# A change to a kernel

A Trainium2 kernel in raw Bass. Each change is traced through the code before it is run; then its result is given, and at the end why.

## The inputs

From the reference program:

~~~python
kernel_name = 'mk_decoder_postln_d2_seqx_r8_d99d10'
~~~

The reference program's inputs, by name, type and shape:

~~~text
x: float32 [64, 128, 128]
ctx_1024: float32 [64, 77, 128]
fside_BxSxS2_0: float32 [64, 128, 77]
mask_BxSxS2_ik1: int32 [64, 128, 77]
L0_attn_fw_Win: float32 [128, 512]
L0_attn_fw_convw: float32 [256, 4]
L0_attn_fw_convb: float32 [256]
L0_attn_fw_Wx: float32 [256, 40]
L0_attn_fw_Wdt: float32 [8, 256]
L0_attn_fw_bdt: float32 [256]
L0_attn_fw_Alog: float32 [256, 16]
L0_attn_fw_D: float32 [256]
L0_attn_fw_Wout: float32 [256, 128]
L0_attn_bw_Win: float32 [128, 512]
L0_attn_bw_convw: float32 [256, 4]
L0_attn_bw_convb: float32 [256]
L0_attn_bw_Wx: float32 [256, 40]
L0_attn_bw_Wdt: float32 [8, 256]
L0_attn_bw_bdt: float32 [256]
L0_attn_bw_Alog: float32 [256, 16]
L0_attn_bw_D: float32 [256]
L0_attn_bw_Wout: float32 [256, 128]
L0_attn_fwn_w: float32 [128]
L0_attn_fwn_b: float32 [128]
L0_attn_fin_w: float32 [128]
L0_attn_fin_b: float32 [128]
L0_attn_ff_W1: float32 [128, 256]
L0_attn_ff_b1: float32 [256]
L0_attn_ff_W2: float32 [256, 128]
L0_attn_ff_b2: float32 [128]
L0_xattn_wq_k: float32 [128, 128]
L0_xattn_wq_b: float32 [128]
L0_xattn_wk_k: float32 [128, 128]
L0_xattn_wk_b: float32 [128]
L0_xattn_wv_k: float32 [128, 128]
L0_xattn_wv_b: float32 [128]
L0_xattn_wo_k: float32 [128, 128]
L0_xattn_wo_b: float32 [128]
L0_ffn_ln1_g: float32 [128]
L0_ffn_ln1_b: float32 [128]
L0_ffn_ln2_g: float32 [128]
L0_ffn_ln2_b: float32 [128]
L0_ffn_wq: float32 [128, 128]
L0_ffn_bq: float32 [128]
L0_ffn_wk: float32 [128, 128]
L0_ffn_bk: float32 [128]
L0_ffn_wv: float32 [128, 128]
L0_ffn_bv: float32 [128]
L0_ffn_wo: float32 [128, 128]
L0_ffn_bo: float32 [128]
L0_ffn_gate_w: float32 [128, 8]
L0_ffn_gate_b: float32 [8]
L0_ffn_w1: float32 [8, 128, 512]
L0_ffn_b1: float32 [8, 512]
L0_ffn_w2: float32 [8, 512, 128]
L0_ffn_b2: float32 [8, 128]
L1_attn_Wq: float32 [128, 128]
L1_attn_Wk: float32 [128, 128]
L1_attn_Wv: float32 [128, 128]
L1_attn_Wo: float32 [128, 128]
L1_attn_qn_w: float32 [8]
L1_attn_kn_w: float32 [8]
L1_xattn_wq_w: float32 [128, 128]
L1_xattn_wq_b: float32 [128]
L1_xattn_wk_w: float32 [128, 128]
L1_xattn_wk_b: float32 [128]
L1_xattn_wv_w: float32 [128, 128]
L1_xattn_wv_b: float32 [128]
L1_xattn_wo_w: float32 [128, 128]
L1_xattn_wo_b: float32 [128]
L1_ffn_clip_x: float32 [1]
L1_ffn_clip_down: float32 [1]
L1_ffn_w_gate: float32 [352, 128]
L1_ffn_w_up: float32 [352, 128]
L1_ffn_w_down: float32 [128, 352]
~~~

## The kernel

This version passes the check below. Parts that the changes do not touch are left out, as marked.

~~~python
from contextlib import ExitStack
import numpy as np
import concourse.bass as bass
from concourse import mybir
F32 = mybir.dt.float32
BF16 = mybir.dt.bfloat16
I32 = mybir.dt.int32
ALU = mybir.AluOpType
ACT = mybir.ActivationFunctionType
AX = mybir.AxisListType
P = 128
B, S, D = 64, 128, 128
S2 = 77
H, DH = 16, 8
GB = 4
NG = B // GB
GT = GB * S
EPS = 1e-5
MASK = (125.0, 61.0 * 2 ** 17, 9.0 * 2 ** 9)
class Count:
    def __init__(self, sem, per):
        self.sem, self.per = sem, per
    def at(self, t, j=0):
        v = t * self.per + j
        return max(v, 0) if isinstance(v, int) else v
class Chain:
    def __init__(self, sem):
        self.sem, self.base, self.n = sem, 0, 0
# ... lines 29 to 49 left out
def attention(nc, const, banks, tag, x_in, x_out, wq, wk, wv, wo, scale, bq=None, bk=None, bv=None, bo=None,
              ctx=None, mask=None, gate=None, ln=None, rms=None, normed=True):
    sk = S if ctx is None else S2
    kt = GB * sk
# ... lines 54 to 56 left out
    VW = H // 2 * VC
# ... lines 58 to 60 left out
    half_pow = const["half_pow"]
    norm_at = (-8, -7)
    if rms:
        slot = {"x": -8, "qt": -7, "kt": -6, "qn": -3, "kn": -2, "v": 3}
        later = {"v": 1, "high": 0, "middle": 1, "squares": 0, "root": 1, "norm": 2}
    elif ln is not None:
# ... lines 67 to 72 left out
    nu = {u: n for n, u in enumerate(uses)}
    Q, K = ("qn", "kn") if rms else ("q", "k")
# ... lines 75 to 79 left out
    with ExitStack() as st:
        def sb(name, shape, dt=F32):
            return st.enter_context(nc.sbuf_tensor(f"{tag}_{name}", shape, dt))
        def sem(name, per=1):
            return Count(nc.alloc_semaphore(f"{tag}_{name}"), per)
# ... lines 85 to 87 left out
        bqk = sb("bqk", [P, 2])
        bvb = sb("bvb", [P, D])
        bob = sb("bob", [P, D])
        lnw = sb("lnw", [P, 2, D])
# ... lines 92 to 97 left out
        gp = sb("gp", [P, 2, GB, S2]) if gate is not None else None
        xn = sb("xn", [P, GB, D]) if ln is not None else None
# ... lines 100 to 104 left out
        qtok = sb("qtok", [P, 2, GB, D]) if rms else None
        sq = sb("sq", [P, 2, GB * D]) if rms else None
        ms = sb("ms", [P, 3, 2, GB * H]) if rms else None
        eps = sb("eps", [P, 1]) if rms else None
        Qs = sb("Qs", [P, 2, H, GT], BF16)
        Ks = sb("Ks", [P, 2, H, kt], BF16)
        vS = sb("vS", [P, 2, GB, D])
        vB = sb("vB", [P, 2, H, VT])
        sm = sb("sm", [P, 2, H, S2]) if mask is not None else None
        den = sb("den", [P, 8, H]) if gate is not None else None
        nm = sb("nm", [P, 2, 3, H])
        nmp = sb("nmp", [P, 2, PARTS, H], BF16)
        nmT = sb("nmT", [P, 2, S], BF16)
        pT = sb("pT", [P, 2, H, S])
        ou = sb("ou", [P, 2, S])
        rden = sb("rden", [P, H])
        on = sb("on", [P, D])
        oT = sb("oT", [P, S])
        r = sb("r", [P, 2, D])
        stat = sb("stat", [P, 2, 8])
# ... lines 125 to 131 stand in the diff
        s_ps = sem("parts_stored", 16 * (PARTS + 1)); s_stk = [sem(f"stack_loaded{l}", 16 * (PARTS + 1)) for l in range(2)]
        s_ln = sem("front_var", 1); s_lp = sem("front_pow", 1); s_xn = sem("front_norm", 1)
        s_neg = sem("neg_ready"); s_sq = sem("squares", 2); s_ms = sem("sums_of_squares", 2); s_rt = sem("roots"); s_qn = sem("qk_normed", 2)
        s_S = sem("scores", 4); s_Sf = sem("scores_used", 4); s_nmp = sem("max_parts"); s_T = sem("max_transposed")
# ... lines 136 to 141 left out
        s_xb = sem("residual_biased"); s_store = sem("stored"); s_bq = sem("q_bias_scaled"); s_dve = nc.alloc_semaphore(f"{tag}_dve_done")
        s_pool = nc.alloc_semaphore(f"{tag}_pool_chain")
        s_step = nc.alloc_semaphore(f"{tag}_passed")
        s_use = s_st if gate is None else s_S
        s_read = s_Sf if gate is None else s_e
# ... lines 147 to 152 stand in the diff
        o_g = x_out.rearrange("(g b) t d -> g t b d", b=GB)
        def columns(t, half, u, lo, n):
            c = 2 * half + u
            return t[:, 4 * c:4 * c + 4, u * VC + lo:u * VC + lo + n]
        def heads(t):
# ... lines 158 to 181 stand in the diff
                sp.dma_start(xp[:, par], x_g[g]).then_inc(s_xp.sem, 16)
                if ctx is not None:
                    sp.dma_start(cx[0:S2], ctx.rearrange("(g b) t d -> g t b d", b=GB)[g]).then_inc(s_xp.sem, 16)
                if mask is not None:
                    sp.dma_start(mi[:], mask.rearrange("(g b) t d -> g t b d", b=GB)[g]).then_inc(s_xp.sem, 16)
            def load_gate(g, par):
                if gate is not None:
                    sp.wait_ge(s_pg.sem, s_pg.at((g - 1) * GB))
                    sp.sem_inc(s_step, 1)
                    sp.dma_start(gp[:, par], gate.rearrange("(g b) t d -> g t b d", b=GB)[g]).then_inc(s_gp[par].sem, 16)
            def save_parts(g, par):
# ... lines 193 to 196 left out
                sp.wait_ge(s_lo.sem, s_lo.at(g, 2))
                at = 0
                for part, times in enumerate(K_TIMES):
# ... lines 200 to 205 stand in the diff
                sp.wait_ge(s_ps.sem, s_ps.at(g + 1))
                sp.wait_ge(s_use.sem, s_use.at((g - 1) * GB))
                at = 0
                for parts in K_TIMES:
                    fill(Qs[at * DH:(at + parts) * DH, par], dram_q[par, 0:parts])
                    at += parts
                fill(Ks[0:ROWS, par], dram_k[par])
            def residual(g, par):
                sp.wait_ge(s_store.sem, s_store.at((g - 1) * 16))
                sp.sem_inc(s_step, 1)
                sp.dma_start(xr[:, par], x_g[g]).then_inc(s_xr[par].sem, 16)
# ... lines 217 to 220 left out
            def turn(i, first=False, last=False):
                for l in range(2):
# ... lines 223 to 228 left out
                        store(g - 2, l)
                    if not (last and l):
                        load_gate(g + 1, 1 - l)
# ... lines 232 to 237 stand in the diff
            sp.wait_ge(s_zero.sem, NZ)
            fill_stack(0, 0)
            turn(0, first=True)
            with sp.Fori(1, TURNS - 1) as i:
                turn(i)
            turn(TURNS - 1, last=True)
            for l in range(2):
                store(NG - 2 + l, l)
# ... lines 246 to 252 stand in the diff
                ins.then_inc(s_pb.sem, 1)
            def prep(u, g, par):
                use(g, u)
                if u == "x":
                    if ln is not None:
                        pe.wait_ge(s_xn.sem, s_xn.at(g + 1))
                    else:
                        pe.wait_ge(s_xp.sem, (g + 1) * 16 * LOADS)
                    for b in range(GB):
                        src = xn[:, b, :] if ln is not None else xp[:, par, b, :]
# ... lines 263 to 279 left out
                if u == "v":
                    for b in range(GB):
                        ins = pe.matmul(bankP[0:sk, b * D:(b + 1) * D], cT[:, b * sk:(b + 1) * sk], w[:, 2, :],
                                        start=True, stop=True)
                done(ins)
            def scores(i, lb, c):
# ... lines 286 to 291 left out
                if mask is not None:
                    o = bankS[c % 2][:, 0:4 * sk].rearrange("p (h k) -> p h k", h=4)
                    for part in range(2):
                        pe.matmul(o, hide[:, part, :], hidden[:, l, q, :].unsqueeze(1).to_broadcast([P, 4, S2]),
                                  start=(part == 0), stop=False)
                for h in range(4):
                    hh = 4 * c + h
                    ins = pe.matmul(bankS[c % 2][:, h * sk:(h + 1) * sk], Qs[:, l, hh, q * S:(q + 1) * S],
                                    Ks[:, l, hh, q * sk:(q + 1) * sk], start=(mask is None), stop=(mask is None or h == 3))
                ins.then_inc(s_S.sem, 1)
            def turn_max(b, lb):
# ... lines 303 to 305 left out
                pe.transpose(bankMb[0:PARTS * H, 0:S], nmp[:, lb % 2].rearrange("p a h -> p (a h)"),
                             identb[:]).then_inc(s_T.sem, 1)
            def shifted(b, lb, c):
# ... lines 309 to 311 left out
                for h in range(4):
                    hh = 4 * c + h
                    o = bankT[c % 2][0:sk, h * S:(h + 1) * S]
                    pe.matmul(o, Ks[:, l, hh, q * sk:(q + 1) * sk], Qs[:, l, hh, q * S:(q + 1) * S],
                              start=True, stop=False)
                    ins = pe.matmul(o, sel[:, hh, 0:sk], nmT[:, lb % 2, :], start=False, stop=True)
                ins.then_inc(s_st.sem, 1)
            def turn_weights(b, lb, c):
                pe.wait_ge(s_pg.sem, s_pg.at(b, c + 1))
                pe.wait_ge(s_ev.sem, s_ev.at(b, c + 1 - 2))
                for h in range(4):
                    ins = pe.transpose(bankT[c % 2][0:sk, h * S:(h + 1) * S], sm[:, lb % 2, 4 * c + h, :], ident[:])
                ins.then_inc(s_tw.sem, 1)
            def values(b, lb, c):
# ... lines 326 to 328 left out
                if gate is not None:
# ... lines 330 to 333 left out
                for j in range(4):
                    ins = pe.matmul(bankO[j * VT:(j + 1) * VT, half * S:(half + 1) * S], vB[:, lb % 2, 4 * c + j, :],
                                    pT[:, lb % 2, 4 * c + j, :], start=(c % 2 == 0), stop=(c % 2 == 1))
# ... lines 337 to 347 left out
            def out(b):
                pe.wait_ge(s_oT.sem, s_oT.at(b + 1))
                pe.wait_ge(s_r.sem, s_r.at(b))
                if gate is None:
                    pe.wait_ge(s_nmT.sem, s_nmT.at(min(b + 4, B) if isinstance(b, int) else b + 4))
                pe.matmul(bankM[:, 0:D], oT[:], w[:, 3, :], start=True, stop=True).then_inc(s_y.sem, 1)
            def step(i, lb, c, live):
# ... lines 355 to 357 left out
                if gate is not None:
# ... lines 359 to 382 left out
                    for c in range(4):
                        step(i, lb, c, lambda k: not (first and lb < k))
                        slots(i, lb, c, last)
            for g in range(2):
# ... lines 387 to 392 stand in the diff
            turn(0, first=True)
            with pe.Fori(1, TURNS - 1) as i:
                turn(i)
            turn(TURNS - 1, last=True)
            for k in range(TAIL):
                for c in range(4):
# ... lines 399 to 408 stand in the diff
            def prep(u, g, par):
                if u == "x":
                    evac(g, "x", xT[:], bankP[:])
                if u == "c":
# ... lines 413 to 420 left out
                if u in ("q", "k", "qn", "kn"):
                    t = 0 if u[0] == "q" else 1
                    n, bias = ((GT, bq), (kt, bk))[t]
                    act.wait_ge(s_lo.sem, s_lo.at(g - 1, t + 1))
                    k = {"scale": scale} if t == 0 else {}
                    if rms:
                        k = {"scale": bqk[:, t:t + 1]}
                    elif bias is not None:
                        k["bias"] = bqk[:, t:t + 1]
                    evac(g, u, qf[:, t, 0:n], bankP[:, 0:n], **k)
            def root(g):
                act.wait_ge(s_ms.sem, s_ms.at(g + 1))
                act.wait_ge(s_qn.sem, s_qn.at(g))
                act.activation(ms[:, 1], ms[:, 0], ACT.Sqrt, scale=1.0 / DH, bias=eps[:]).then_inc(s_rt.sem, 1)
            def exp(b, lm, c):
# ... lines 436 to 438 left out
                src = bankT[c % 2][0:sk, :]
                act.activation(pT[0:sk, p, 4 * c:4 * c + 4, :].rearrange("p h t -> p (h t)"), src, ACT.Exp).then_inc(s_e.sem, 1)
# ... lines 441 to 450 left out
            def step(i, lb, c, live):
                b = 8 * i + lb
                if c == 0 and live(3):
                    act.wait_ge(s_pv.sem, s_pv.at(b - 3 + 1))
                    act.wait_ge(s_ot.sem, s_ot.at(b - 3))
                    act.activation(ou[:].rearrange("p a t -> p (a t)"), bankO[:, 0:2 * S], ACT.Copy).then_inc(s_ou.sem, 1)
                if gate is not None:
# ... lines 458 to 466 left out
                if c == 0 and live(4):
                    act.wait_ge(s_o2.sem, s_o2.at(b - 4 + 1))
                    act.wait_ge(s_y.sem, s_y.at(b - 4))
                    act.activation(oT[:], bankY[:, 0:S], ACT.Copy).then_inc(s_oT.sem, 1)
            def slots(i, lb, c, last):
# ... lines 472 to 475 left out
                if rms:
                    now, g, par = due(slot["kt"] + later["root"], 4 * (lb % GB) + c, i, lb // GB, last)
                    if now:
                        root(g)
            def turn(i, first=False, last=False):
                for lb in range(8):
# ... lines 482 to 493 stand in the diff
            turn(TURNS - 1, last=True)
            for k in range(TAIL):
                for c in range(4):
# ... lines 497 to 509 stand in the diff
                for b in range(GB):
                    ins = v.bn_stats(lst[:, b, 0:6], xp[:, par, b, :])
                ins.then_inc(ch.sem, 1)
                v.wait_ge(ch.sem, ch.next())
# ... lines 514 to 520 left out
            def front_norm(v, ch, g, par):
# ... lines 522 to 528 left out
                v.tensor_tensor(xn[:], xn[:], lnw[:, 0, :].unsqueeze(1).to_broadcast([P, GB, D]), ALU.mult).then_inc(ch.sem, 1)
                v.wait_ge(ch.sem, ch.next())
                v.sem_inc(s_xpfree.sem, 1)
                v.tensor_tensor(xn[:], xn[:], lnw[:, 1, :].unsqueeze(1).to_broadcast([P, GB, D]), ALU.add).then_inc(s_xn.sem, 1)
            def masks(v, ch, g, par):
                v.wait_ge(s_xp.sem, (g + 1) * 16 * LOADS)
                v.wait_ge(s_S.sem, s_S.at((g - 1) * GB))
                v.tensor_scalar(hidden[:, par], mi[:], 1.0, -MASK[0], ALU.subtract, ALU.mult).then_inc(s_neg.sem, 1)
            def squares(v, ch, g, t):
                v.wait_ge(s_sq.sem, s_sq.at(g, t + 1))
                v.wait_ge(s_rt.sem, s_rt.at(g))
                v.tensor_reduce(ms[:, 0, t, :].rearrange("p (b h) -> p b h", h=H),
                                sq[:, t, :].rearrange("p (b d h) -> p b h d", d=DH, h=H), AX.X, ALU.add).then_inc(s_ms.sem, 1)
            def rms_norm(v, ch, g):
# ... lines 543 to 545 left out
                for t in range(2):
                    v.wait_ge(s_pf.sem, s_pf.at(g, nu["qt" if t == 0 else "kt"] + 1))
                    q4 = qtok[:, t].rearrange("p b (d h) -> p b d h", d=DH)
                    v.tensor_tensor(q4, q4, ms[:, 2, t, :].rearrange("p (b h) -> p b h", h=H).unsqueeze(2).to_broadcast([P, GB, DH, H]), ALU.mult).then_inc(s_qn.sem, 1)
# ... lines 550 to 558 left out
            def value_rows(v, ch, g, par):
                v.wait_ge(s_pb.sem, s_pb.at(g, nu["v"] + 1))
                v.wait_ge(s_vb.sem, s_vb.at((g - 1) * GB))
                src = bankP[0:sk, :].rearrange("p (b d) -> p b d", b=GB)
                if bv is not None:
                    ins = v.tensor_tensor(vS[0:sk, par], src, bvb[0:sk, :].unsqueeze(1).to_broadcast([sk, GB, D]), ALU.add)
                else:
                    ins = v.tensor_copy(vS[0:sk, par], src)
                ins.then_inc(s_pf.sem, 1)
            work = [(slot["v"] + later["v"], value_rows), (part_slot[0] + later["high"], lambda v, ch, g, par: high(v, ch, g, 0)),
# ... lines 569 to 571 left out
            if ln is not None:
                work += [(norm_at[0], front_stats), (norm_at[1], front_norm)]
            if mask is not None:
                work += [(1, masks)]
            if rms:
# ... lines 577 to 580 left out
            def maximum(v, ch, b, lb, c):
                l, q, p = lb // GB, lb % GB, lb % 2
                v.wait_ge(s_S.sem, s_S.at(b, c + 1))
                if c == 0 and gate is None:
                    v.wait_ge(s_T.sem, s_T.at(b - 1))
                src = bankS[c % 2][:, 0:4 * sk].rearrange("p (h k) -> p h k", h=4)
# ... lines 587 to 598 left out
            def maxima_rows(v, ch, b, lm):
                v.wait_ge(s_T.sem, s_T.at(b + 1))
                v.wait_ge(s_st.sem, s_st.at(b - 1))
                v.tensor_copy(nmT[0:PARTS * H, lm % 2, :], bankMb[0:PARTS * H, 0:S]).then_inc(s_nmT.sem, 1)
            def weights_copied(v, ch, b, lm, c):
                v.wait_ge(s_tw.sem, s_tw.at(b, c + 1))
                v.wait_ge(s_pv.sem, s_pv.at(b - 2, c + 1))
                v.tensor_copy(pT[0:sk, lm % 2, 4 * c:4 * c + 4, :].rearrange("p h t -> p (h t)"), bankT[c % 2][0:sk, :]).then_inc(s_ev.sem, 1)
            def weighted(v, ch, b, lm):
# ... lines 608 to 610 left out
                if gate is not None:
                    v.wait_ge(s_e.sem, s_e.at(b + 1))
                v.reciprocal(rden[:], o[:, :, DH] if gate is None else den[:, lm, :].rearrange("p (a u j) -> p a j u", a=2, u=2)).then_inc(ch.sem, 1)
                v.wait_ge(ch.sem, ch.next())
                v.tensor_tensor(heads(on[:]), o[:, :, 0:DH], rden[:].unsqueeze(2).to_broadcast([P, H, DH]),
                                ALU.mult).then_inc(s_on.sem, 1)
            def add_residual(v, ch, b, lm, loaded, biased):
                v.wait_ge(s_y.sem, s_y.at(b + 1))
                if lm % GB == 0 and bo is None:
                    v.wait_ge(s_xr[lm // GB].sem, loaded)
                if lm % GB == 0 and bo is not None:
# ... lines 622 to 640 left out
            def step(v, ch, i, lb, c, live):
                b = 8 * i + lb
                if live(0):
                    maximum(v, ch, b, lb, c)
                    if c == 3 and gate is None:
                        split_maxima(v, ch, b, lb)
                if c == 0 and live(1) and gate is None:
                    maxima_rows(v, ch, b - 1, (lb - 1) % 8)
                if gate is not None:
# ... lines 650 to 658 left out
                    t, lm = i + (lb - 4) // 8, (lb - 4) % 8
                    add_residual(v, ch, b - 4, lm, (t + 1) * 16, 2 * t + lm // GB + 1)
            def prologue(v, ch):
# ... lines 662 to 668 stand in the diff
                    for c in range(4):
                        step(v, ch, i, lb, c, lambda k: not (first and lb < k))
                        for z, f in work:
                            now, g, par = due(z, 4 * (lb % GB) + c, i, lb // GB, last)
# ... lines 673 to 676 left out
                    for c in range(4):
                        step(v, ch, TURNS, k, c, lambda n: k < n)
            of_seq = (4 if gate is None else 1) + (2 if normed else 0)
            of_group = (4 if ln is not None else 0) + (1 if rms else 0)
# ... lines 681 to 688 stand in the diff
            n = 1
            if gate is None:
                for p in range(2):
                    for half in range(2):
# ... lines 693 to 695 left out
            if rms:
# ... lines 697 to 699 left out
            if mask is not None:
                for part in range(2):
                    pool.wait_ge(s_pool, n)
                    pool.memset(hide[:, part, :], 0.0).then_inc(s_pool, 1)
                    pool.wait_ge(s_pool, n + 1)
                    pool.affine_select(out=hide[:, part, :], in_=hide[:, part, :], compare_op=ALU.not_equal, fill=-MASK[1 + part], base=0,
                                       pattern=[[-1, P]], channel_multiplier=1).then_inc(s_pool, 1)
# ... lines 707 to 713 stand in the diff
                    pool.wait_ge(s_xn.sem, s_xn.at(g))
                    pool.tensor_tensor(lvar[:, 1, :], lvar[:, 0, :], half_pow[:, 0:GB], ALU.pow).then_inc(s_lp.sem, 1)
                else:
# ... lines 717 to 732 left out
            work = [(norm_at[0] + 1 if ln is not None else 2 if mask is not None else slot[turned] + 1, front),
# ... lines 734 to 736 left out
            def spread(i, b, lm):
# ... lines 738 to 743 left out
                src = vS[0:sk, l, q, :].rearrange("p (a j u d) -> p a u j d", a=2, u=2, d=DH)
                for half in range(2):
                    for u in range(2):
                        ins = pool.tensor_copy(columns(vB[0:sk, p], half, u, 0, DH), src[:, half, u])
                ins.then_inc(s_vb.sem, 1)
            def gated(b, lm, c, loaded):
# ... lines 750 to 753 left out
                pool.tensor_tensor(ws, ws, gp[:, lm // GB, lm % GB, :].unsqueeze(1).to_broadcast([P, 4, S2]), ALU.mult).then_inc(s_pg.sem, 1)
            def step(i, lb, c, live):
                b = 8 * i + lb
                if gate is not None:
# ... lines 758 to 761 left out
                if c == 1 and lb % GB == 0 and bo is not None and live(1):
                    t, l = (i, 0) if lb else (i - 1, 1)
                    pool.wait_ge(s_xr[l].sem, (t + 1) * 16)
                    pool.sem_inc(s_step, 1)
                    pool.tensor_tensor(xr[:, l], xr[:, l], bob[:].unsqueeze(1).to_broadcast([P, GB, D]), ALU.add).then_inc(s_xb.sem, 1)
                if c == 1 and live(1):
                    spread(i if lb else i - 1, b - 1, (lb - 1) % 8)
                if c == 0 and normed and live(5):
# ... lines 770 to 772 left out
                    pool.tensor_tensor(var[:, lm % 2, 1:2], var[:, lm % 2, 0:1], half_pow[:, 0:1], ALU.pow).then_inc(s_pw.sem, 1)
# ... lines 774 to 792 left out
def experts(nc, const, banks, x, x1, y, a):
    E, F = 8, 512
# ... lines 795 to 802 left out
    ident, half_pow = const["ident"], const["half_pow"]
    g_, b_, gw, gb, w1, b1, w2, b2 = [a["L0_ffn_" + n] for n in
                                      ("ln2_g", "ln2_b", "gate_w", "gate_b", "w1", "b1", "w2", "b2")]
    with ExitStack() as st:
        def sb(name, shape, dt=F32):
            return st.enter_context(nc.sbuf_tensor(f"moe_{name}", shape, dt))
        def sem(name, per=1):
            return Count(nc.alloc_semaphore(f"moe_{name}"), per)
# ... lines 811 to 818 left out
        lnw = sb("lnw", [P, 2])
# ... lines 820 to 852 left out
        s_wf = sem("front_weights"); s_w = sem("weights"); s_set = sem("setup"); s_pool = sem("pool_setup")
        s_x1 = [sem(f"x1_loaded{l}", 16) for l in range(2)]; s_x = [sem(f"x_loaded{l}", 16) for l in range(2)]
        s_zero = sem("rows_zeroed")
# ... lines 856 to 866 left out
        s_step = nc.alloc_semaphore("moe_passed")
        NW, NWF = 4 + E, 4
# ... lines 869 to 878 left out
        def _(sp):
            def load_w(dst, src):
                sp.dma_start(dst, src).then_inc(s_w.sem, 16)
# ... lines 882 to 892 left out
            sp.dma_start(gbs[:], gb.rearrange("(a e) -> a e", a=1).to_broadcast([P, E])).then_inc(s_wf.sem, 16)
            for n, t in enumerate((g_, b_)):
                sp.dma_start(lnw[:, n:n + 1], t.rearrange("(d a) -> d a", a=1)).then_inc(s_wf.sem, 16)
# ... lines 896 to 900 left out
            for z in range(GB):
                sp.dma_start(in_z[z], zero[:]).then_inc(s_zero.sem, 16)
            load_w(b1s[:], b1)
            load_w(b2s[:].rearrange("p e d -> p (e d)"), b2.rearrange("e d -> (e d)").rearrange("(a n) -> a n", a=1).to_broadcast([P, E * D]))
            for e in range(E):
                load_w(w1s[:, e, :], w1[e])
            for h in range(2):
                load_w(w2s[:, h * E // 2:(h + 1) * E // 2], w2[h * E // 2:(h + 1) * E // 2].rearrange("e (c f) d -> f e c d", f=P))
# ... lines 909 to 1018 left out
        def _(act):
            def normed(dst, src, g):
                for b in range(GB):
                    ins = act.activation(dst[:, b, 0:D], src[:, b, :], ACT.Identity, scale=scl[:, g, 0, b:b + 1], bias=scl[:, g, 1, b:b + 1])
# ... lines 1023 to 1037 left out
            def copied(g, l):
# ... lines 1039 to 1041 left out
                act.activation(hT[:, l, :], banks[l], ACT.Identity, scale=lnw[:, 0:1], bias=lnw[:, 1:2]).then_inc(s_hT.sem, 1)
# ... lines 1043 to 1052 left out
            def w2_copied(q, j):
# ... lines 1054 to 1057 left out
                act.activation(w2e[:, j].rearrange("p c d -> p (c d)"), w2s[:, e].rearrange("p c d -> p (c d)"), ACT.Copy).then_inc(s_w2.sem, 1)
# ... lines 1059 to 1070 left out
            act.wait_ge(s_w.sem, 16 * NW)
# ... lines 1072 to 1086 left out
        def _(dve):
# ... lines 1088 to 1106 left out
            def choose():
# ... lines 1108 to 1113 left out
                every = lambda t: t.unsqueeze(1).to_broadcast([P, TILES, E])
                each = lambda t: t.unsqueeze(2).to_broadcast([P, TILES, E])
# ... lines 1116 to 1122 left out
            def route():
# ... lines 1124 to 1133 left out
                count = upto[:, :, TILES - 1:TILES].to_broadcast([P, E, TILES])
                then(dve.tensor_tensor(place[:], count, full[:].unsqueeze(1).to_broadcast([P, E, TILES]), ALU.is_gt))
# ... lines 1136 to 1141 left out
                then(dve.tensor_tensor(place[:], place[:], used[:, 3, :].unsqueeze(2).to_broadcast([P, E, TILES]), ALU.add))
                then(dve.tensor_tensor(each(place[:]), each(place[:]), chosen, ALU.mult))
                then(dve.tensor_reduce(row[:].rearrange("p g b -> p (g b)"), all_experts(place[:]), AX.X, ALU.add))
                then(dve.tensor_tensor(of[:], used[0:1, 1, :].unsqueeze(1).to_broadcast([1, SORTED, E]),
                                       number[0:1, :].unsqueeze(2).to_broadcast([1, SORTED, E]), ALU.is_le))
# ... lines 1147 to 1155 left out
            def copied(q, l):
# ... lines 1157 to 1160 left out
                dve.tensor_scalar(hT[:, l, :], banks[l], lnw[:, 0:1], lnw[:, 1:2], ALU.mult, ALU.add).then_inc(s_hq.sem, 1)
# ... lines 1162 to 1217 left out
            dve.wait_ge(s_w.sem, 16 * NW)
# ... lines 1219 to 1231 left out
        def _(pool):
# ... lines 1233 to 1252 left out
            def powers(s_in, s_mid_, s_out, g, l):
                pool.wait_ge(s_in.sem, s_in.at(g + 1))
                pool.sem_inc(s_step, 1)
                pool.tensor_tensor(scl[:, g, 0, :], nv[:, l, 0, :], half_pow[:, 0:GB], ALU.pow).then_inc(s_mid_.sem, 1)
# ... lines 1257 to 1266 left out
            pool.wait_ge(s_zero.sem, 16 * GB)
# ... lines 1268 to 1299 left out
def mamba(nc, const, banks, x, y, a):
    DI, NS, RANK, CK, NC = 256, 16, 8, 4, 2
# ... lines 1302 to 1310 left out
    ident, half_pow = const["ident"], const["half_pow"]
# ... lines 1312 to 1334 left out
    def use(g, d, name):
        if isinstance(g, int):
# ... lines 1337 to 1358 left out
    def side(at, g, d, k):
        for what in at[d].get(k, []):
# ... lines 1361 to 1366 left out
            if not isinstance(g, int) or happens(g, d, kind):
                yield what
    with ExitStack() as st:
        def sb(name, shape, dt=F32):
            return st.enter_context(nc.sbuf_tensor(f"m_{name}", shape, dt))
        def sem(name, per=1):
            return Count(nc.alloc_semaphore(f"m_{name}"), per)
# ... lines 1374 to 1384 left out
        wo = sb("wo", [P, 2, NC, D])
# ... lines 1386 to 1417 left out
        s_w = sem("weights"); s_set = sem("setup"); s_A = sem("rates"); s_x = sem("x_loaded", 16)
# ... lines 1419 to 1421 left out
        s_u = sem("u"); s_tz = [sem(f"tanh_gate{c}") for c in range(NC)]; s_sz = sem("gate", 2); s_xd = sem("xd")
# ... lines 1423 to 1432 left out
        s_nrm = sem("normed"); s_yT = sem("sum_turned"); s_md = sem("relu", 2); s_ff = sem("ff_normed"); s_xr = [sem(f"residual_loaded{l}", 16) for l in range(2)]; s_o = sem("out")
        s_dve = nc.alloc_semaphore("m_dve_done"); s_pool = nc.alloc_semaphore("m_pool_setup")
        s_act = nc.alloc_semaphore("m_act_setup"); s_step = nc.alloc_semaphore("m_passed")
        NW = 2 * 12 + 6
# ... lines 1437 to 1449 left out
        def _(sp):
            def load_w(dst, src):
                sp.dma_start(dst, src).then_inc(s_w.sem, 16)
            def row(t, n):
                return t.rearrange("(a d) -> a d", a=1).to_broadcast([n, t.shape[0]])
            sp.dma_start(xg[:, 0], x_g[0]).then_inc(s_x.sem, 16)
            for d in range(2):
                W = lambda n: par_(pre[d] + n)
                load_w(win[:, d, :], W("Win"))
                load_w(convw[:, d * CK * DI:(d + 1) * CK * DI], row(W("convw").rearrange("c k -> (c k)"), P))
                load_w(cb[:, d, :], W("convb"))
                for lo, n, at in ((0, RANK, 0), (RANK, NS, BROW), (RANK + NS, NS, CROW)):
                    sp.wait_ge(s_set.sem, s_set.at(1))
                    load_w(wx[:, d, :, at:at + n], W("Wx").rearrange("(c p) j -> p c j", p=P)[:, :, lo:lo + n])
# ... lines 1464 to 1475 left out
            def spread_B(n, g, d):
# ... lines 1477 to 1481 left out
                sp.dma_start(Bb[:, d].rearrange("p s t -> p (s t)"),
                             Bd[d].rearrange("s t -> (s t)").rearrange("(a n) -> a n", a=1).to_broadcast([P, NS * GT])).then_inc(s_Bb[d].sem, 16)
# ... lines 1484 to 1491 left out
            def residual(g, l, turn):
                sp.wait_ge(s_store[l].sem, s_store[l].at(turn))
                sp.sem_inc(s_step, 1)
                sp.dma_start(xo[:, l], x_g[g]).then_inc(s_xr[l].sem, 16)
# ... lines 1496 to 1515 left out
        def _(pe):
            pe.wait_ge(s_w.sem, 16 * NW)
# ... lines 1518 to 1624 left out
        def _(act):
            act.wait_ge(s_w.sem, 16 * NW)
            act.wait_ge(s_set.sem, 2)
            act.activation(A[:], A[:], ACT.Exp).then_inc(s_act, 1)
            act.activation(cb[:], cb[:], ACT.Copy, scale=0.5).then_inc(s_act, 1)
            act.activation(wo[:], wo[:], ACT.Copy, scale=0.5).then_inc(s_act, 1)
            act.activation(nw[:, 1:2], nw[:, 1:2], ACT.Copy, scale=2.0).then_inc(s_act, 1)
# ... lines 1632 to 1638 left out
            def prep(at, n, d, what):
# ... lines 1640 to 1643 left out
                if what == "xT":
                    o, free = src("xT")
                    act.activation(xTp[:, :, PADS:], o.rearrange("p (b t) -> p b t", b=GB), ACT.Copy).then_inc(free, 1)
                if what in ("c0", "c1"):
# ... lines 1648 to 1650 left out
                    act.activation(cc[:, c, :], o, ACT.Identity, scale=0.5, bias=cb[:, d, c:c + 1]).then_inc(s_cc.sem, 1)
                    act.activation(tu[:, c, :], o, ACT.Tanh, scale=0.5, bias=cb[:, d, c:c + 1]).then_inc(free, 1)
                if what in ("z0", "z1"):
# ... lines 1654 to 1656 left out
                    act.activation(tz[:, c, :], o, ACT.Tanh, scale=0.5).then_inc(s_tz[c].sem, 1)
                if what == "xd":
# ... lines 1659 to 1663 left out
                    act.activation(ch_hi[CROW:, :], o[CROW:CROW + NS, :], ACT.Copy).then_inc(s_hi.sem, 1)
                    act.activation(Cs[0:NS, d, :], o[CROW:CROW + NS, :], ACT.Copy).then_inc(free, 1)
                    act.wait_ge(s_pf[7].sem, s_pf[7].at(at("xd")[1] + 1))
                    act.sem_inc(s_xd.sem, 1)
                if what == "move":
                    act.wait_ge(s_rest.sem, s_rest.at(n + 1))
                    act.activation(ch_mid[CROW:, :], ch_r[CROW:, :], ACT.Copy).then_inc(s_mid.sem, 1)
                    act.activation(Cs[32:32 + NS, d, :], ch_r[CROW:, :], ACT.Copy).then_inc(s_Csh.sem, 1)
# ... lines 1672 to 1680 left out
                if what == "exp":
                    act.wait_ge(s_ab.sem, s_ab.at(n + 1))
                    act.activation(flat(cc[:]), flat(cc[:]), ACT.Exp, scale=-1.0).then_inc(s_z.sem, 1)
# ... lines 1684 to 1688 left out
            def output(at, g, d):
# ... lines 1690 to 1692 left out
                act.activation(nrm[:, d].rearrange("p b d -> p (b d)"), banks[k], ACT.Copy).then_inc(s_pf[k].sem, 1)
# ... lines 1694 to 1698 left out
            def forward(at, g, l, what):
# ... lines 1700 to 1707 left out
                if what == "yT":
                    act.activation(yTb[:], banks[k], ACT.Identity, scale=nw[:, 0:1], bias=nw[:, 2:3])
                    act.activation(yT[:], banks[k], ACT.Identity, scale=nw[:, 0:1], bias=nw[:, 1:2]).then_inc(s_pf[k].sem, 1)
                    act.wait_ge(s_pf[k].sem, s_pf[k].at(m + 1))
                    act.sem_inc(s_yT.sem, 1)
                elif what == "f":
                    act.wait_ge(s_o.sem, s_o.at(g))
                    act.activation(ff[:].rearrange("p b d -> p (b d)"), banks[k], ACT.Copy).then_inc(s_pf[k].sem, 1)
# ... lines 1716 to 1720 left out
            def decay(n, d, k):
# ... lines 1722 to 1725 left out
                act.activation(decays[k % AHEAD], dt[:, d, c, :], ACT.Exp, scale=A[:, d, c, s:s + 1]).then_inc(s_dA.sem, 1)
# ... lines 1727 to 1751 left out
        def _(dve):
# ... lines 1753 to 1812 left out
            def forward(v, ch, at, g, l, what, turn):
# ... lines 1814 to 1817 left out
                if what == "f_affine":
                    v.wait_ge(s_ff.sem, s_ff.at(g + 1))
                    v.wait_ge(s_xr[l].sem, s_xr[l].at(turn + 1))
# ... lines 1821 to 1834 left out
            def prologue(v, ch):
                v.wait_ge(s_w.sem, 16 * NW)
# ... lines 1837 to 1877 left out
        def _(pool):
# ... lines 1879 to 1911 left out
            def power(j, n):
                pool.wait_ge(s_var[j].sem, s_var[j].at(n + 1))
                pool.tensor_tensor(ovar[:, j, 1, :], ovar[:, j, 0, :], half_pow[:, 0:GB], ALU.pow).then_inc(s_pw[j].sem, 1)
# ... lines 1915 to 1950 left out
def quantized(nc, const, banks, x, y, a):
    I = 352
    IC = 3
# ... lines 1954 to 1958 left out
    ident, identb, ones_row, half_pow = const["ident"], const["identb"], const["ones_row"], const["half_pow"]
    with ExitStack() as st:
        def sb(name, shape, dt=F32):
            return st.enter_context(nc.sbuf_tensor(f"q_{name}", shape, dt))
        def sem(name, per=1):
            return Count(nc.alloc_semaphore(f"q_{name}"), per)
# ... lines 1965 to 1971 left out
        wq = sb("wq", [P, 2 * IC, D], BF16)
# ... lines 1973 to 1999 left out
        s_ld = [sem(f"x_loaded{c}") for c in range(LC)]
        s_w = sem("weights"); s_setup = sem("setup"); s_sig = sem("sigmoid_exp"); s_wq = sem("weights_quantized")
# ... lines 2002 to 2013 left out
        NW = 7
# ... lines 2015 to 2020 left out
        def _(sp):
            def load_w(dst, src):
                sp.dma_start(dst, src).then_inc(s_w.sem, 16)
# ... lines 2024 to 2097 left out
        def _(act):
            act.wait_ge(s_w.sem, 16 * NW)
            act.activation(sig[:], clip[:], ACT.Exp, scale=-1.0).then_inc(s_sig.sem, 1)
            act.wait_ge(s_wt.sem, s_wt.at(0, 1))
            act.activation(wT[:].rearrange("p c d -> p (c d)"), bankAb[:, 0:2 * IC * P], ACT.Copy).then_inc(s_wT.sem, 1)
            act.wait_ge(s_wt.sem, s_wt.at(0, 2))
            act.activation(wdT[:, 0:2, :].rearrange("p c d -> p (c d)"), bankAb[:, 0:2 * D], ACT.Copy)
            act.activation(wdT[0:IL, 2, :], bankAb[0:IL, 2 * D:3 * D], ACT.Copy).then_inc(s_wT.sem, 1)
            act.wait_ge(s_k.sem, s_k.at(1))
            def copied(g, par):
                act.wait_ge(s_xt.sem, s_xt.at(g + 1))
                act.wait_ge(s_gu.sem, s_gu.at(g - 1))
                act.activation(xT[:, par, :], bankAb[:, 0:GT], ACT.Copy).then_inc(s_xT.sem, 1)
# ... lines 2111 to 2114 left out
            def tanh(g):
                for c in range(IC):
                    act.wait_ge(s_gu.sem, s_gu.at(g, c + 1))
                    act.wait_ge(s_h.sem, s_h.at(g - 1, c + 1))
                    act.activation(th[:, c, :], banks[2 + 2 * c], ACT.Tanh, scale=kt[:, c:c + 1]).then_inc(s_th.sem, 1)
# ... lines 2120 to 2155 left out
        def _(dve):
# ... lines 2157 to 2171 left out
            def prologue(v, ch):
                v.wait_ge(s_w.sem, 16 * NW)
                v.wait_ge(s_setup.sem, s_setup.at(1))
# ... lines 2175 to 2181 left out
                for c in range(2 * IC):
                    whole(v, ch, wq[:, c, :], wgu[:, c, :], wgu[:, c, :], winv[:, c:c + 1]).then_inc(ch.sem, 1)
# ... lines 2184 to 2245 left out
            def turn2(v, ch, i):
                last = isinstance(i, int) and i == TURNS - 1
                for l in range(2):
# ... lines 2249 to 2253 left out
                    v.tensor_tensor(r[:, l].rearrange("p (b d) -> p b d", b=GB), banks[2 + l].rearrange("p (b d) -> p b d", b=GB),
                                    dsc[:].unsqueeze(1).to_broadcast([P, GB, D]), ALU.mult).then_inc(s_yr.sem, 1)
# ... lines 2256 to 2274 left out
        def _(pool):
# ... lines 2276 to 2280 left out
            pool.sem_inc(s_setup.sem, 1)
# ... lines 2282 to 2290 left out
            def scales(g, l):
                pool.wait_ge(s_ov.sem, s_ov.at(g + 1))
                pool.sem_inc(s_step, 1)
                pool.tensor_tensor(osc[:, g, 0, :], ovar[:, l, 0, :], half_pow[:, 0:GB], ALU.pow).then_inc(s_pw.sem, 1)
# ... lines 2295 to 2309 left out
def constants(nc, st, banks):
    ident = st.enter_context(nc.sbuf_tensor("ident", [P, P], F32))
    identb = st.enter_context(nc.sbuf_tensor("identb", [P, P], BF16))
    ones_row = st.enter_context(nc.sbuf_tensor("ones_row", [1, P], F32))
    sel = st.enter_context(nc.sbuf_tensor("sel", [P, H, P], BF16))
    half_pow = st.enter_context(nc.sbuf_tensor("half_pow", [P, 4 * GB], F32))
    s = nc.alloc_semaphore("constants")
    with nc.Block() as block:
        @block.gpsimd
        def _(pool):
# ... lines 2320 to 2323 left out
            pool.memset(half_pow[:], -0.5).then_inc(s, 1)
# ... lines 2325 to 2329 left out
            for part in range(3):
                pool.affine_select(out=sel[:], in_=sel[:], compare_op=ALU.not_equal, fill=1.0, base=-part * H,
                                   pattern=[[-1, H], [0, P]], channel_multiplier=1).then_inc(s, 1)
                pool.wait_ge(s, 8 + part)
    return {"ident": ident, "identb": identb, "ones_row": ones_row, "sel": sel, "half_pow": half_pow}
def build(nc, a, out, stages="MXFNYQ"):
# ... lines 2336 to 2340 left out
    def cross0(x, y):
        attention(nc, const, banks, "x0", x, y, *of("L0_xattn_", "wq_k", "wk_k", "wv_k", "wo_k"), root8,
                  *of("L0_xattn_", "wq_b", "wk_b", "wv_b", "wo_b"), ctx=a["ctx_1024"], mask=a["mask_BxSxS2_ik1"],
                  gate=a["fside_BxSxS2_0"])
# ... lines 2345 to 2347 left out
    def attention1(x, y):
        attention(nc, const, banks, "a1", x, y, *of("L1_attn_", "Wq", "Wk", "Wv", "Wo"), DH ** -0.5,
                  rms=of("L1_attn_", "qn_w", "kn_w"))
# ... lines 2351 to 2402 left out
~~~

## The check

Each version is built for the chip and then run in the instruction-level simulator with its race detector on. The run must end, and the outputs must be finite and agree with the reference within bounds. A version can fail by a data race, a semaphore race, a deadlock, NaN or inf, wrong values, a read of memory that it has not written, or a refusal by the build. The simulator fills memory that was never written with NaN and refuses most reads of bytes that still belong to an earlier tile. The race detector takes semaphore waits and drains, with what follows from them, as order. Queue order serves between TensorE's matmuls and transposes, except in the row-tile case below; on another engine it does not order a compute instruction's write after an earlier compute instruction's read, whatever the distance. It also counts as data races, when nothing orders them, two engines on one PSUM bank and 32-partition quadrant, reads included; two matmuls from different row tiles of one tiling mode into one bank and quadrant; and two Pool instructions in which different Q7 cores both read or both write the same 16 partitions, the cores being counted from each operand's start partition. A wait on an engine's compute instruction covers its earlier compute instructions. Most reads of SBUF or PSUM bytes last written under another tensor's name are refused, padding included.

## Change 1, to the kernel above

~~~diff
--- before.py
+++ after.py
@@ -125,7 +125,7 @@
         var = sb("var", [P, 2, 2])
         lst = sb("lst", [P, GB, 8]) if ln is not None else None
         lvar = sb("lvar", [P, 2, GB]) if ln is not None else None
-        s_w = sem("weights"); s_setup = sem("setup"); s_zero = sem("zeroed"); s_xp = sem("x_loaded"); s_xr = [sem(f"residual_loaded{l}", 16) for l in range(2)]
+        s_w = sem("weights"); s_setup = sem("setup"); s_zero = sem("zeroed"); s_zero1 = sem("second_stacks_zeroed"); s_xp = sem("x_loaded"); s_xr = [sem(f"residual_loaded{l}", 16) for l in range(2)]
         s_xpfree = sem("x_used"); s_pb = sem("proj_written", NU); s_pf = sem("proj_evacuated", NU)
         s_hi = sem("hi_ready", 2); s_r1 = sem("rest1_ready", 2)
         s_mid = sem("mid_ready", 2); s_lo = sem("lo_ready", 2)
@@ -147,6 +147,7 @@
         bankS, bankT, bankO, bankP, bankM, bankY = banks[0:2], banks[2:4], banks[4], banks[5], banks[6], banks[7]
         bankMb = bankM.bitcast(BF16)
         NZ = 2 + (gate is None) + (sk < P)
+        zeros = half_pow[:, 0:1].unsqueeze(1).to_broadcast([P, H, GT // 2])
         NW = sum(1 for t in (bq, bk, bv, bo) if t is not None) + 4 + (2 if ln is not None else 0) + (2 if rms else 0)
         block = st.enter_context(nc.Block())
         x_g = x_in.rearrange("(g b) t d -> g t b d", b=GB)
@@ -158,24 +159,24 @@
             return t.rearrange("p (h d) -> p h d", h=H)
         @block.sync
         def _(sp):
-            n = 0
             def load_w(dst, src):
                 sp.dma_start(dst, src).then_inc(s_w.sem, 16)
-            for j, t in enumerate((wq, wk, wv, wo)):
-                load_w(w[:, j, :], t)
-            for j, t in enumerate((bq, bk)):
-                if t is not None:
-                    load_w(bqk[:, j:j + 1], t.rearrange("(d a) -> d a", a=1))
-            if rms:
-                for j, t in enumerate(rms):
-                    load_w(bqk[:, j:j + 1], t)
-            if bv is not None:
-                load_w(bvb[:], bv.rearrange("(a d) -> a d", a=1).to_broadcast([P, D]))
-            if bo is not None:
-                load_w(bob[:], bo.rearrange("(a d) -> a d", a=1).to_broadcast([P, D]))
-            if ln is not None:
-                for j, t in enumerate(ln):
-                    load_w(lnw[:, j, :], t.rearrange("(a d) -> a d", a=1).to_broadcast([P, D]))
+            def load_weights():
+                if ln is not None:
+                    for j, t in enumerate(ln):
+                        load_w(lnw[:, j, :], t.rearrange("(a d) -> a d", a=1).to_broadcast([P, D]))
+                for j, t in enumerate((wq, wk, wv, wo)):
+                    load_w(w[:, j, :], t)
+                for j, t in enumerate((bq, bk)):
+                    if t is not None:
+                        load_w(bqk[:, j:j + 1], t.rearrange("(d a) -> d a", a=1))
+                if rms:
+                    for j, t in enumerate(rms):
+                        load_w(bqk[:, j:j + 1], t)
+                if bv is not None:
+                    load_w(bvb[:], bv.rearrange("(a d) -> a d", a=1).to_broadcast([P, D]))
+                if bo is not None:
+                    load_w(bob[:], bo.rearrange("(a d) -> a d", a=1).to_broadcast([P, D]))
             def load_x(g, par):
                 sp.wait_ge(s_xpfree.sem, s_xpfree.at(g))
                 sp.sem_inc(s_step, 1)
@@ -200,6 +201,8 @@
                     save(dram_k[par, at:at + times], qp[:, 1, part:part + 1, 0:kt].to_broadcast([P, times, kt]))
                     at += times
             def fill_stack(g, par):
+                if isinstance(g, int) and g == 1:
+                    sp.wait_ge(s_zero1.sem, 2)
                 def fill(stack_rows, parts):
                     sp.dma_start(stack_rows.rearrange("p h t -> p (h t)"),
                                  parts.rearrange("a (d h) t -> (a d) (h t)", d=DH)).then_inc(s_stk[par].sem, 16)
@@ -232,6 +235,7 @@
                         fill_stack(g + 1, 1 - l)
                     residual(g, l)
             load_x(0, 0)
+            load_weights()
             load_x(1, 1)
             load_gate(0, 0)
             save_parts(0, 0)
@@ -246,7 +250,6 @@
             sp.wait_ge(s_store.sem, NG * 16)
         @block.tensor
         def _(pe):
-            pe.wait_ge(s_w.sem, 16 * NW)
             def use(g, u):
                 pe.wait_ge(s_pf.sem, s_pf.at(g, nu[u]))
             def done(ins):
@@ -387,6 +390,8 @@
                 for u in uses:
                     if g == 0 or slot[u] < 0:
                         prep(u, g, g)
+                    if g == 0 and u == "x":
+                        pe.wait_ge(s_w.sem, 16 * NW)
             pe.wait_ge(s_zero.sem, NZ)
             if mask is not None:
                 pe.wait_ge(s_setup.sem, 1)
@@ -399,10 +404,13 @@
                     step(TURNS, k, c, lambda n: k < n)
         @block.scalar
         def _(act):
-            act.wait_ge(s_w.sem, 16 * NW)
-            if rms or bq is not None:
-                act.activation(bqk[:, 0:1], bqk[:, 0:1], ACT.Copy, scale=scale).then_inc(s_bq.sem, 1)
-                act.wait_ge(s_bq.sem, 1)
+            def clear_queries(par, zeroed):
+                act.activation(Qs[:, par].bitcast(F32), zeros, ACT.Copy, scale=0.0).then_inc(zeroed, 1)
+            def scale_bias():
+                act.wait_ge(s_w.sem, 16 * NW)
+                if rms or bq is not None:
+                    act.activation(bqk[:, 0:1], bqk[:, 0:1], ACT.Copy, scale=scale).then_inc(s_bq.sem, 1)
+                    act.wait_ge(s_bq.sem, 1)
             def evac(g, u, dst, src, **k):
                 act.wait_ge(s_pb.sem, s_pb.at(g, nu[u] + 1))
                 act.activation(dst, src, ACT.Identity, **k).then_inc(s_pf.sem, 1)
@@ -482,12 +490,17 @@
                     for c in range(4):
                         step(i, lb, c, lambda k: not (first and lb < k))
                         slots(i, lb, c, last)
+            clear_queries(0, s_zero.sem)
             for g in range(2):
                 for u in uses:
                     if rms and u == "qn":
                         root(g)
                     if u != "v" and (g == 0 or slot[u] < 0):
                         prep(u, g, g)
+                    if g == 0 and u == "x":
+                        scale_bias()
+                if g == 0:
+                    clear_queries(1, s_zero1.sem)
             turn(0, first=True)
             with act.Fori(1, TURNS - 1) as i:
                 turn(i)
@@ -497,13 +510,7 @@
                     step(TURNS, k, c, lambda n: k < n)
         @block.vector
         def _(dve):
-            dve.memset(Ks[:], 0.0).then_inc(s_zero.sem, 1)
-            if gate is None:
-                dve.memset(nmT[:], 0.0).then_inc(s_zero.sem, 1)
-            if sk < P:
-                dve.memset(pT[:], 0.0).then_inc(s_zero.sem, 1)
-            dve.wait_ge(s_w.sem, 16 * NW)
-            dve.wait_ge(s_setup.sem, 1)
+            dve.memset(Ks[:, 0], 0.0).then_inc(s_zero.sem, 1)
             def front_stats(v, ch, g, par):
                 v.wait_ge(s_xp.sem, (g + 1) * 16 * LOADS)
                 v.wait_ge(s_xn.sem, s_xn.at(g))
@@ -662,7 +669,16 @@
                 for g in range(2):
                     for z, f in work:
                         if g == 0 or z < 0:
+                            if g == 0 and f is (front_norm if ln is not None else value_rows):
+                                v.wait_ge(s_w.sem, 16 * NW)
                             f(v, ch, g, g)
+                    if g == 0:
+                        if gate is None:
+                            v.memset(nmT[:], 0.0).then_inc(s_zero.sem, 1)
+                        if sk < P:
+                            v.memset(pT[:], 0.0).then_inc(s_zero.sem, 1)
+                        v.memset(Ks[:, 1], 0.0).then_inc(s_zero1.sem, 1)
+                        v.wait_ge(s_setup.sem, 1)
             def turn(v, ch, i):
                 first, last = isinstance(i, int) and i == 0, isinstance(i, int) and i == TURNS - 1
                 for lb in range(8):
@@ -681,8 +697,6 @@
             looped(dve, s_dve, TURNS, 8 * of_seq + 2 * of_group, prologue, turn, tail)
         @block.gpsimd
         def _(pool):
-            pool.wait_ge(s_w.sem, 16 * NW)
-            pool.sem_inc(s_step, 1)
             ins = pool.memset(vB[:], 0.0)
             ins.then_inc(s_pool, 1)
             pool.wait_ge(s_pool, 1)
@@ -707,7 +721,6 @@
                     n += 2
             pool.wait_ge(s_pool, n)
             pool.nop().then_inc(s_setup.sem, 1)
-            pool.memset(Qs[:], 0.0).then_inc(s_zero.sem, 1)
             def front(g):
                 if ln is not None:
                     pool.wait_ge(s_ln.sem, s_ln.at(g + 1))
~~~

### Trace

1. The diff, in order.
 - New semaphore `s_zero1`, waited at 2.
 - `zeros`: a [P, 16, 256] broadcast view of `half_pow[:, 0:1]`.
 - SP: weight loads move into `load_weights()`, after `load_x(0, 0)`; `fill_stack` with g == 1 waits `s_zero1` at 2.
 - PE: the `s_w` wait moves behind prep "x" of group 0.
 - ACT: `clear_queries` writes `Qs[:, par]`; `scale_bias` moves behind "x"; the leading `s_w` wait goes.
 - DVE: `Ks` is cleared by halves; the `nmT` and `pT` memsets and the `s_setup` wait move behind the g == 0 work; `s_w` is waited at `front_norm` or `value_rows`.
 - Pool: the `s_w` wait, its `s_step` increment and the `Qs` memset go.

2. Is the ACT clear legal, and does it write zeros? `Qs` is [P, 2, 16, 512] BF16, so `Qs[:, par].bitcast(F32)` is [P, 16, 256], the shape of `zeros`. The input is -0.5 with scale 0.0, giving fp32 zero. As BF16 halves that is 0 and 0, both adding nothing in a matmul. SBUF to SBUF on ScalarE is allowed. `half_pow` is written by `pool.memset(half_pow[:], -0.5)` in the constants block, under its own name, before this stage. Legal and finite.

3. Does `s_zero` still reach NZ? NZ = 2 + (gate is None) + (sk < P). For self attention that is 3: `Ks[:, 0]`, `Qs[:, 0]`, `nmT`. For the gated cross attention, sk = 77, it is also 3: `Ks[:, 0]`, `Qs[:, 0]`, `pT`. The wait is for the full total, so the order of increments does not matter.

4. Could the late memsets form a cycle? SP runs load_x(0), the weights, load_x(1), load_gate, save_parts(0), and only then `sp.wait_ge(s_zero.sem, NZ)`. DVE's g == 0 work needs projections from PE, whose prologue precedes its own `s_zero` wait, and nothing from the stacks. DVE then clears `nmT` or `pT`, and SP and PE proceed. load_x(1) waits for the first input to be used, which needs only group 0 and weights issued before it. No cycle in the printed lines.

5. Is the second half zeroed before its first fill? In turn 0, l = 0 calls `fill_stack(1, 1)` with integer g = 1, so the `s_zero1` wait at 2 is emitted: one from ACT's `clear_queries(1, ...)`, one from DVE's `Ks[:, 1]`. A middle turn has a symbolic g, the last has g well above 1; neither needs it, being later on SP. PE reads those halves behind the stack load, which is issued after that wait. Closed.

6. Do weight readers keep an order? PE's "x" is transposes of `xp` or `xn` with `ident`; `w` is read after the moved wait, provided the left-out use order starts with inputs. ACT reads `bqk` after `scale_bias`. DVE reads `lnw` in `front_norm` and `bvb` in `value_rows`; the wait precedes the first, and without `ln` it precedes `value_rows`. With `ln`, `front_stats` reads only `xp`. Fine as printed.

7. Pool reads `bob` in `pool.tensor_tensor(xr[:, l], xr[:, l], bob[:]...)`. Its own `s_w` wait is gone; does something else carry it? The first such read is late in turn 0 (lb = 4, c = 1), or lb = 0 if sequence 0 is not excluded. Before it Pool has spread earlier sequences, whose `vS` comes from DVE's `value_rows`, after DVE's `s_w` wait. The wait inside `spread` is left out, but the values it copies need one. That chain carries the order.

8. `pT` memset against ACT: `exp` waits for PE work behind PE's `s_zero` wait. `nmT` memset against the DVE copy in `maxima_rows`: that waits `s_T`, also behind PE's `s_zero` wait. Both are ordered.

9. What did the early `dve.wait_ge(s_setup.sem, 1)` protect? Pool raises `s_setup` after its setup memsets. DVE reads none of `vB` or `hide`. In the rms stage, `eps` is a [P, 1] tensor read by ACT: `act.activation(ms[:, 1], ms[:, 0], ACT.Sqrt, scale=1.0 / DH, bias=eps[:])`. No printed line writes `eps`; Pool's setup has an `if rms:` block, body left out, just before the `s_setup` increment, the only visible place for that write.

10. Which waits precede `root(0)`? `s_ms.at(1)` = 2 and `s_qn.at(0)` = 0; the second passes at once. `s_ms` is raised by DVE's `squares`. Before the change, DVE had waited `s_setup` first, so Pool's write reached ACT through `s_ms`. Now the DVE prologue runs every g == 0 item, both `squares` included, and only afterwards `v.wait_ge(s_setup.sem, 1)`. For `root(1)` the chain survives; for `root(0)` it does not.

11. Does another chain bring Pool before `root(0)`? ACT's earlier work is `clear_queries(0)`, "x", `scale_bias`, "qt" and "kt", on PE results. PE waits `s_setup` only with a mask, and its `s_zero` wait comes after the prologue. `s_zero` no longer has a Pool increment, and its waiters come later. `squares` waits `s_sq` and `s_rt.at(0)` = 0. The writer of `s_sq` is left out: if Pool squares `qtok`, its queue would carry the order. The printed `slot["kt"]` with `later["squares"] = 0` suits squares made by ACT during evacuation, but does not prove it.

12. What would the machine show? Pool's setup is a few memsets, starting at once; `root(0)` waits for x, weights, two projections and a reduction. The bytes are probably there in time, so the value is likely right. The Trainium skill states that engines run in parallel and synchronise only through semaphores, so timing is no order, and the detector reports the pair.

13. Weighing: zero counts, cycle and second stacks close. The riskiest point is `eps`, written by Pool and read by ACT in the first `root` of the rms stage, with its only visible chain moved behind the use. It rests on left-out setup and `s_sq` lines. The forecast is a data race on `eps`; a pass remains possible if Pool raises `s_sq`.

Verdict before the run: it fails with a data race (chance of passing: 27 in 100).

### Result

The version failed with a data race.

~~~text
RaceCondition: Single-core race (core 0)
READ(a1_eps) without proper synchronization with prior op WRITE(a1_eps) which is Pool instruction #2580, but this READ is only synchronized with Pool instructions through #2570.
Prior Instruction I-29551 :  PL Memset wait:S[a1_pool_chain]>=9 out=[dt.float32@a1_eps_set:[[1, 128], [1, 1]]] mode=Const constant=872415232  update:S[a1_pool_chain]++1
Current Instruction I-27456 : ACT Activation wait:S[a1_qk_normed]>=0 out=[dt.float32@a1_ms_set+128:[[384, 128], [1, 128]]] in=[dt.float32@a1_ms_set:[[384, 128], [1, 128]], dt.float32@a1_eps_set:[[1, 128], [1, 1]], 0.125, 0] func=ActivationFunctionType.Sqrt  update:S[a1_roots]++1
~~~

## Trying a fix

Steps 9 and 10 found this: the message pairs Pool's `a1_eps` memset, #2580, with ACT's Sqrt in `root`, ordered after Pool only through #2570. Moving DVE's `s_setup` wait behind the group 0 work set it off. ACT, the only printed reader, needs that wait before its first `root`.

~~~diff
--- before.py
+++ after.py
@@ -495,4 +495,5 @@
                 for u in uses:
                     if rms and u == "qn":
+                        act.wait_ge(s_setup.sem, 1)
                         root(g)
                     if u != "v" and (g == 0 or slot[u] < 0):
~~~

Pool raises `s_setup` after its wait on `s_pool`, which likely counts the `eps` memset, so the new ACT wait orders that write before every `root`. Pool's printed setup waits for no other engine, so no cycle arises, and no count changes. The risk is a second race that the first report hid, perhaps among the later stages or the moved clears; steps 3 to 5 make this unlikely. Chance of passing: 87 in 100.

The patched version passed the check.

The pass confirms that ACT lacked order with Pool's `eps` write; the patched version was not run on a chip. The wait cures this. It stands before both prologue roots, so the second, for `g` = 1, is redundant. It gives up only the freedom to start the first root before Pool's setup ends. The pass agrees with the forecast's guess that the `s_pool` wait counts the memset, but does not prove it: the lines that set its count are left out, and in the check a wait on a compute instruction covers that engine's earlier compute instructions. DVE's late `s_setup` wait was left in.

## Why change 1 failed

The deciding rule is the check's: a read must be ordered after an earlier write on another engine, by waits or by what follows from them. Before the change, DVE's `s_setup` wait stood ahead of its prologue, so each `squares`, and through `s_ms` each `root`, inherited Pool's setup.

On a chip the Trainium skill's overview says engines run in parallel and synchronise only through semaphores. The read is therefore unordered there too, and an early one would give a wrong root; whether it ever comes early is not run.

The trace in hindsight. Steps 9 to 11 decided it, and steps 9 and 10 hold.

Step 9 inferred the writer from the left-out `if rms:` body; the message confirms a Pool memset. Step 11 left open whether Pool raises `s_sq`; the result settles that no such chain covers the write. The rival chains that steps 10 and 11 dismissed, mask, `s_zero` and `s_qn.at(0)` = 0, recount correctly.

Steps 6 and 7 rested partly on left-out lines (the order of `uses`, the waits in `spread`); the patched version keeps those arrangements, so the simulator found no fault there. The sums in steps 3 and 5 (3, 3 and 2) recount.

To carry over. When a wait at the head of one engine's stream is moved later, list which other engines inherited that order through its semaphores, and check their reads and writes that no longer follow it, such as the read of a constant used as an activation bias.
